# A change to a kernel

A Trainium2 kernel in raw Bass. Each change is traced through the code before it is run; then its result is given, and at the end why.

## The kernel

This version passes the check below. Parts that the changes do not touch are left out, as marked.

~~~python
import numpy as np
import concourse.bass as bass
from concourse import mybir
from contextlib import ExitStack
F32 = mybir.dt.float32
BF16 = mybir.dt.bfloat16
ALU = mybir.AluOpType
ACT = mybir.ActivationFunctionType
X_AXIS = mybir.AxisListType.X
P = 128
# ... lines 11 to 16 stand in the diff
    stack = ExitStack()
    with stack:
        def sb(name, shape, dt=F32):
            return stack.enter_context(nc.sbuf_tensor(name, shape, dt))
        sem = shared.sem
        NP = NB // 2
        X, C, ident, half = shared.X, shared.C, shared.ident, shared.half
# ... lines 24 to 32 left out
        mv = sb("mv", [P, NB, 2])
        vare = sb("vare", [P, NB])
        rstd = sb("rstd", [P, NB])
        xn = sb("xn", [P, 2, 2, T])
# ... lines 37 to 55 left out
        PS = [stack.enter_context(nc.psum_tensor(f"ps{i}", [P, 512], F32)) for i in range(8)]
        sx, sc_, sw = sem("x_in"), sem("ctx_in"), sem("w_in")
        s_id = sem("ident_ready")
        s_mv = sem("mv_ready")
        s_rstd = sem("rstd_ready")
        s_xn = sem("xn_ready")
        s_tp = sem("thetaphi_done")
        s_g = sem("g_done")
        s_tps = sem("thetaphi_sb")
        s_gs = sem("g_sb")
        s_sc = sem("scores_done")
        s_nm = sem("nmax_ready")
        s_ex = sem("exp_done")
# ... lines 69 to 81 left out
        s_h = sem("h_ready")
# ... lines 83 to 85 left out
        s_dv = sem("dve_chain")
# ... lines 87 to 93 left out
        def _(pool):
# ... lines 95 to 98 left out
            pool.affine_select(out=ident[:, :], in_=ident[:, :], compare_op=ALU.not_equal, fill=1.0, base=0,
                               pattern=[[-1, P]], channel_multiplier=1).then_inc(s_id, 1)
# ... lines 101 to 155 left out
            def link(ins):
                n[0] += 1
                ins.then_inc(s_dv, 1)
                dve.wait_ge(s_dv, n[0])
# ... lines 160 to 291 left out
def stage_b(nc, shared, conv_cols, w_qg, w_kv, rw, rot, w_out):
    stack = ExitStack()
    with stack:
        def sb(name, shape, dt=F32):
            return stack.enter_context(nc.sbuf_tensor(name, shape, dt))
        sem = shared.sem
# ... lines 298 to 303 stand in the diff
        wo = sb("b_wo", [P, 2, T])
        rws = sb("b_rw", [P, H, DV, 2])
        rwd = sb("b_rwd", [P, H, DV])
        wtmp = sb("b_wtmp", [P, 2, T])
# ... lines 308 to 311 left out
        mv = sb("b_mv", [P, L, 2])
        vare = sb("b_vare", [P, L])
        rstd = sb("b_rstd", [P, L])
        xn = sb("b_xn", [P, 2, 2, T])
        XT = sb("b_XT", [P, 2, L + 1, P])
# ... lines 317 to 321 left out
        D = sb("b_D", [P, L, H])
# ... lines 323 to 336 left out
        sg = sb("b_sg", [P, L, H])
# ... lines 338 to 341 left out
        S = sb("b_S", [P, 2, L * H])
# ... lines 343 to 350 left out
        on = sb("b_on", [P, 2, 4, T])
        oT = sb("b_oT", [P, 2, 2 * T])
        PS = [stack.enter_context(nc.psum_tensor(f"b_ps{i}", [P, 512], F32)) for i in range(8)]
        s_w, s_cw, s_rw, s_wo, s_tg = sem("b_w_in"), sem("b_cw_in"), sem("b_rw_in"), sem("b_wo_in"), sem("b_trig_in")
        s_lp = sem("b_consts")
        s_wd = sem("b_weights_ready")
        s_mv, s_rstd = sem("b_mv"), sem("b_rstd")
        s_xn, s_t, s_xt, s_y, s_xc, s_p = sem("b_xn"), sem("b_transposed"), sem("b_xT_sb"), sem("b_conv"), sem("b_xc"), sem("b_proj")
        s_qgd, s_kv = sem("b_qgd_sb"), sem("b_kv_sb")
        s_qr, s_kr = sem("b_q_rot"), sem("b_k_rot")
        s_abs, s_sg = sem("b_abs"), sem("b_sig")
# ... lines 362 to 365 left out
        s_dv, s_pl = sem("b_dve_chain"), sem("b_pool_chain")
        block = stack.enter_context(nc.Block())
        @block.sync
        def _(sp):
            sp.dma_start(cw[:, :, :], conv_cols).then_inc(s_cw, 16)
            sp.dma_start(wa[:, :, 0:384], w_qg.rearrange("(c p) n -> p c n", p=P)).then_inc(s_w, 16)
            sp.dma_start(wb[:, :, :], w_kv.rearrange("(c p) n -> p c n", p=P)).then_inc(s_w, 16)
# ... lines 373 to 378 stand in the diff
            def link(ins):
# ... lines 380 to 385 stand in the diff
            pool.memset(half[:, :], -0.5).then_inc(s_lp, 1)
            pool.wait_ge(s_lp, 1)
            pool.wait_ge(s_mv, 1)
            pool.tensor_tensor(rstd[:, :], vare[:, :], half[:, 0:L], ALU.pow).then_inc(s_rstd, 1)
            pool.wait_ge(s_tg, 16)
            def rot_k(g):
                pool.wait_ge(s_kv, 4 * (g + 1))
                ls = slice(4 * g, 4 * g + 4)
                k = KV[:, ls, 0:P]
                cos = trig[:, 0, ls, :].unsqueeze(2).broadcast_to([P, 4, 2 * H, 4])
                sin = trig[:, 1, ls, :].unsqueeze(2).broadcast_to([P, 4, H, 4])
                nsin = trig[:, 2, ls, :].unsqueeze(2).broadcast_to([P, 4, H, 4])
# ... lines 398 to 426 left out
        def _(act):
            for g in range(NG + 1):
# ... lines 429 to 437 left out
                if g > 0:
                    for l in (2 * g - 2, 2 * g - 1):
                        act.wait_ge(s_p, l + 1)
                        bank = PS[2 + 2 * (l % 2)]
# ... lines 442 to 460 left out
            def link(ins):
                n[0] += 1
                ins.then_inc(s_dv, 1)
                dve.wait_ge(s_dv, n[0])
# ... lines 465 to 588 left out
            def transposes(g):
                pe.wait_ge(s_xn, g + 1)
                if g:
                    pe.wait_ge(s_xt, g)
                for c in range(2):
                    for j in range(2):
                        last = nc.tensor.transpose(PS[c][:, j * P:(j + 1) * P], xn[:, g % 2, j, c * P:(c + 1) * P], ident[:, :])
                last.then_inc(s_t, 1)
# ... lines 597 to 629 left out
def stage_c(nc, shared, gamma):
    stack = ExitStack()
    with stack:
        def sb(name, shape, dt=F32):
            return stack.enter_context(nc.sbuf_tensor(name, shape, dt))
        sem = shared.sem
        X, C, ident, half = shared.X, shared.C, shared.ident, shared.half
        H, D = 8, 16
# ... lines 638 to 640 left out
        ROWS = 6 * D
        gam = sb("c_gamma", [P, 1])
        stats = sb("c_stats", [P, NB, 6])
        mv = sb("c_mv", [P, NB, 2])
        vare = sb("c_vare", [P, NB])
        rstd = sb("c_rstd", [P, NB])
        ksp = sb("c_ksp", [P, 3, NB, T], BF16)
# ... lines 648 to 666 stand in the diff
        PM = [stack.enter_context(nc.psum_tensor(f"c_pm{i}", [P, 512], F32)) for i in range(2)]
        PE2 = [stack.enter_context(nc.psum_tensor(f"c_pe{i}", [P, 1024], F32)) for i in range(2)]
        PV = stack.enter_context(nc.psum_tensor("c_pv", [P, 512], F32))
        PZ = stack.enter_context(nc.psum_tensor("c_pz", [P, 512], F32))
        s_gam, s_ks, s_kd, s_kin, s_one, s_ones = sem("c_gamma_in"), sem("c_ksplit"), sem("c_k_stored"), sem("c_k_loaded"), sem("c_ones"), sem("c_one_rows")
        s_mv, s_rstd, s_xn = sem("c_mv"), sem("c_rstd"), sem("c_xn")
# ... lines 673 to 680 left out
        s_s2, s_ex, s_pv, s_ri, s_ret, s_x3 = sem("c_scoresT"), sem("c_exp"), sem("c_pv_done"), sem("c_rinv"), sem("c_ret"), sem("c_x3")
        s_dv, s_pl = sem("c_dve_chain"), sem("c_pool_chain")
        block = stack.enter_context(nc.Block())
        @block.sync
        def _(sp):
# ... lines 686 to 688 left out
            for j, part in enumerate(KPART):
                for hb in range(0, NB, 4):
                    for b in range(hb, hb + 4):
                        sp.dma_start(KS[D * j:D * (j + 1), b, :, :], kd[part, :, b, :].rearrange("(h d) t -> d h t", d=D)).then_inc(s_kin, 16)
            def parts_of_q(b):
                sp.wait_ge(s_q, b + 1)
                sp.dma_start(qd[b].rearrange("j p t -> p j t"), qsp[:, b % 2, :, :]).then_inc(s_qd[b % 2], 16)
                sp.wait_ge(s_qd[b % 2], 16 * (b // 2 + 1))
                if b >= 2:
                    sp.wait_ge(s_s2, 4 * (b - 1))
                for j, part in enumerate(QPART):
                    sp.dma_start(QS[D * j:D * (j + 1), b % 2, :, :], qd[b, part].rearrange("(h d) t -> d h t", d=D)).then_inc(s_qin[b % 2], 16)
            def rows_of_max(b):
                sp.wait_ge(s_ms, b + 1)
                sp.dma_start(md[b], nms[:, b % 2, :, :]).then_inc(s_md, 16)
                sp.wait_ge(s_md, 16 * (b + 1))
# ... lines 705 to 710 stand in the diff
        @block.gpsimd
        def _(pool):
            n = [0]
            def link(ins):
                n[0] += 1
# ... lines 716 to 723 stand in the diff
            pool.memset(VZ[:, :, :, :, :, :], 0.0).then_inc(s_one, 1)
            pool.wait_ge(s_mv, 1)
            pool.tensor_tensor(rstd[:, :], vare[:, :], half[:, 0:NB], ALU.pow).then_inc(s_rstd, 1)
            pool.tensor_copy(ksp[:, 0, :, :], C[:, :, :]).then_inc(s_ks, 1)
            pool.wait_ge(s_ks, 1)
            link(pool.tensor_tensor(kr[:, :, :], C[:, :, :], ksp[:, 0, :, :], ALU.subtract))
            pool.tensor_copy(ksp[:, 1, :, :], kr[:, :, :]).then_inc(s_ks, 1)
            pool.wait_ge(s_ks, 2)
            pool.tensor_tensor(ksp[:, 2, :, :], kr[:, :, :], ksp[:, 1, :, :], ALU.subtract).then_inc(s_ks, 2)
            def split_q(b):
                pool.wait_ge(s_qh, b + 1)
                pool.tensor_tensor(qr[:, b % 2, :], xn[:, b % 2, :], qsp[:, b % 2, 0, :], ALU.subtract).then_inc(s_qr1, 1)
                pool.wait_ge(s_qm, b + 1)
                pool.tensor_tensor(qsp[:, b % 2, 2, :], qr[:, b % 2, :], qsp[:, b % 2, 1, :], ALU.subtract).then_inc(s_q, 1)
            def add(b):
# ... lines 739 to 741 left out
            for b in range(NB):
                if b + 1 < NB:
                    split_q(b + 1)
                if b:
                    add(b - 1)
            add(NB - 1)
        @block.scalar
        def _(act):
            def hi_mid(b):
                act.wait_ge(s_xn, b + 1)
                if b >= 2:
                    act.wait_ge(s_qd[b % 2], 16 * (b // 2))
                nc.scalar.copy(qsp[:, b % 2, 0, :], xn[:, b % 2, :]).then_inc(s_qh, 1)
                act.wait_ge(s_qr1, b + 1)
# ... lines 756 to 762 stand in the diff
                        act.wait_ge(s_pv, b - 1)
                    nc.scalar.activation(pT[:, b % 2, u // 2, 4 * (u % 2):4 * (u % 2) + 4, :], PE2[u % 2][:, :].rearrange("p (h q) -> p h q", h=4),
                                         ACT.Exp, scale=D ** -0.5).then_inc(s_ex, 1)
                if b + 2 < NB:
                    hi_mid(b + 2)
        @block.vector
        def _(dve):
            n = [0]
            def link(ins):
                n[0] += 1
                ins.then_inc(s_dv, 1)
                dve.wait_ge(s_dv, n[0])
            for b in range(NB):
                last = nc.vector.bn_stats(stats[:, b, :], X[:, b, :])
# ... lines 777 to 887 left out
                    max_rows(b + 1)
def stage_d(nc, shared, w_router, router_bias, w_gate, w_up, w_down, out):
    stack = ExitStack()
    with stack:
# ... lines 892 to 984 stand in the diff
            def link(ins):
                n[0] += 1
                ins.then_inc(s_dv, 1)
                dve.wait_ge(s_dv, n[0])
            for b in range(NB):
                last = nc.vector.bn_stats(stats[:, b, :], X[:, b, :])
            link(last)
            for b in range(NB):
# ... lines 993 to 1073 stand in the diff
    stack = ExitStack()
    with stack:
        shared = Shared()
        shared.sem = lambda name: stack.enter_context(nc.semaphore(name))
        shared.X = stack.enter_context(nc.sbuf_tensor("X", [P, NB, T], F32))
# ... lines 1079 to 1086 stand in the diff
    import concourse.bacc as _bacc
    from concourse import mybir as _mybir
    from concourse.bass_utils import run_bass_kernel_spmd as _run
    a = {k: np.asarray(v) for k, v in inputs.items()}
    two = lambda m: np.ascontiguousarray(np.concatenate([m, m], axis=0))
    def own_half(w):
        z = np.zeros_like(w)
        return np.stack([np.concatenate([w, z]), np.concatenate([z, w])], axis=1)
    host = {
# ... lines 1096 to 1098 left out
        "col_consts": np.stack([two(a["L0_xattn_theta_b"]), two(a["L0_xattn_phi_b"]), two(a["L0_xattn_g_b"]), a["L0_xattn_out_b"]], axis=1),
# ... lines 1100 to 1127 left out
~~~

## The check

Each version is built for the chip and then run in the instruction-level simulator with its race detector on. The run must end, and the outputs must be finite and agree with the reference within bounds. A version can fail by a data race, a semaphore race, a deadlock, NaN or inf, wrong values, a read of memory that it has not written, or a refusal by the build. The simulator fills memory that was never written with NaN and refuses most reads of bytes that still belong to an earlier tile.

## Change 1, to the kernel above

~~~diff
--- before.py
+++ after.py
@@ -11,6 +11,9 @@
 NB = 8
 T = 256
 EPS = 1e-5
+N_EXPERT = 64
+OVER_TILES = 32
+N_TILES = N_EXPERT + OVER_TILES
 class Shared:
     pass
 def stage_a(nc, shared, x, ctx_in, theta_wT, phi_wT, g_wT, out_wT2, col_consts, gamma2, beta2):
@@ -298,6 +301,9 @@
         X, ident, half = shared.X, shared.ident, shared.half
         L, H, DK, DV = NB, 16, 8, 16
         NG = L // 2
+        zeros = sb("b_zeros", [P, T])
+        s_z = sem("b_zeros_ready")
+        shared.n_zero_dmas = 6
         cw = sb("b_cw", [P, 2, 2])
         wa = sb("b_wa", [P, 2, 400])
         wb = sb("b_wb", [P, 2, 384])
@@ -373,6 +379,10 @@
             sp.dma_start(rws[:, :, :, :], rw.partition_broadcast(P)).then_inc(s_rw, 16)
             sp.dma_start(trig[:, :, :, :], rot.partition_broadcast(P)).then_inc(s_tg, 16)
             sp.dma_start(wo[:, :, :], w_out.rearrange("(c p) n -> p c n", p=P)).then_inc(s_wo, 16)
+            sp.wait_ge(s_z, 1)
+            per = N_TILES // shared.n_zero_dmas
+            for j in range(shared.n_zero_dmas):
+                sp.dma_start(shared.XG[P * per * j:P * per * (j + 1), :].rearrange("(p t) d -> p t d", p=P), zeros[:, :].unsqueeze(1).broadcast_to([P, per, T])).then_inc(shared.s_zeroed, 16)
         @block.gpsimd
         def _(pool):
             n = [0]
@@ -380,6 +390,8 @@
                 n[0] += 1
                 ins.then_inc(s_pl, 1)
                 pool.wait_ge(s_pl, n[0])
+            pool.memset(zeros[:, :], 0.0).then_inc(s_z, 1)
+            pool.wait_ge(s_z, 1)
             for l in range(L):
                 link(pool.memset(lp1[:, l, :], float(l + 1)))
             link(pool.memset(XT[:, :, 0, :], 0.0))
@@ -648,19 +660,18 @@
         kr = sb("c_kr", [P, NB, T])
         KS = sb("c_KS", [P, NB, H, T], BF16)
         VZ = sb("c_VZ", [P, NB, NC, 2, 4, 32])
-        one3 = sb("c_one3", [3, H * T], BF16)
         OZ = sb("c_OZ", [P, 2, 32])
         xn = sb("c_xn", [P, 2, T])
         qsp = sb("c_qsp", [P, 2, 3, T], BF16)
         qr = sb("c_qr", [P, 2, T])
         QS = sb("c_QS", [P, 2, H, T], BF16)
+        one3 = QS[0:3, 1, :, :].rearrange("p h t -> p (h t)")
         nm = sb("c_nm", [P, 2, H, NC])
         nmr = sb("c_nmr", [16, P])
         nmT = sb("c_nmT", [16, P])
         nms = sb("c_nms", [16, 2, 3, P], BF16)
         pT = sb("c_pT", [P, 2, NC, H, T])
-        rinv = sb("c_rinv", [P, 2, T])
-        ret = sb("c_ret", [P, 2, T])
+        rinv, ret = kr[:, 0:2, :], kr[:, 2:4, :]
         kd = nc.dram_tensor("k_parts", (3, P, NB, T), BF16, kind="Internal").ap()
         md = nc.dram_tensor("max_parts", (NB, 16, 3, P), BF16, kind="Internal").ap()
         qd = nc.dram_tensor("q_parts", (NB, 3, P, T), BF16, kind="Internal").ap()
@@ -705,6 +716,7 @@
                 sp.dma_start(QS[ROWS:ROWS + 3, b % 2, :, :].rearrange("j h (c q) -> j (h c) q", c=NC), md[b].rearrange("r j q -> j r q")).then_inc(s_min[b % 2], 16)
             parts_of_q(0)
             rows_of_max(0)
+            sp.wait_ge(s_ones, 16)
             for b in range(1, NB):
                 parts_of_q(b)
                 rows_of_max(b)
@@ -716,8 +728,8 @@
                 ins.then_inc(s_pl, 1)
                 pool.wait_ge(s_pl, n[0])
             pool.dma_start(gam[:, :], gamma.partition_broadcast(P)).then_inc(s_gam, 16)
-            link(pool.memset(one3[:, :], 1.0))
-            pool.dma_start(KS[ROWS:ROWS + 3, :, :, :].rearrange("j b h t -> j b (h t)"), one3[:, :].unsqueeze(1).broadcast_to([3, NB, H * T])).then_inc(s_ones, 16)
+            link(pool.memset(one3, 1.0))
+            pool.dma_start(KS[ROWS:ROWS + 3, :, :, :].rearrange("j b h t -> j b (h t)"), one3.unsqueeze(1).broadcast_to([3, NB, H * T])).then_inc(s_ones, 16)
             link(pool.memset(OZ[:, :, :], 0.0))
             link(pool.memset(OZ[:, 0, 0:D], 1.0))
             pool.memset(OZ[:, 1, D:2 * D], 1.0).then_inc(s_one, 1)
@@ -756,7 +768,11 @@
                 nc.scalar.copy(qsp[:, b % 2, 1, :], qr[:, b % 2, :]).then_inc(s_qm, 1)
             hi_mid(0)
             hi_mid(1)
-            for b in range(NB):
+            act.wait_ge(shared.s_zeroed, 16 * shared.n_zero_dmas)
+            for b in range(NB):
+                n = shared.w_gate.shape[1] // NB
+                for buf, w in ((shared.WG, shared.w_gate), (shared.WU, shared.w_up)):
+                    act.dma_start(buf[:, :, n * b:n * (b + 1)], w[:, n * b:n * (b + 1)].rearrange("(c p) n -> p c n", p=P)).then_inc(shared.s_wgu, 16)
                 for u in range(4):
                     act.wait_ge(s_s2, 4 * b + u + 1)
                     if b >= 2 and u == 0:
@@ -892,93 +908,206 @@
         def sb(name, shape, dt=F32):
             return stack.enter_context(nc.sbuf_tensor(name, shape, dt))
         sem = shared.sem
-        X, ident, half = shared.X, shared.ident, shared.half
-        E, F, K = 64, 64, 4
+        X, ident, half, WG, WU, XG = shared.X, shared.ident, shared.half, shared.WG, shared.WU, shared.XG
+        E, F, K = N_EXPERT, 64, 4
+        I32, U32 = mybir.dt.int32, mybir.dt.uint32
         FW = w_gate.shape[1]
-        NK = FW // 512
-        EC = FW // F
-        WG = sb("d_WG", [P, 2, FW])
-        WU = sb("d_WU", [P, 2, FW])
+        NG = E // 4
+        NOG = OVER_TILES // 4
+        NSH = (FW - E * F) // P
+        NPAIR = NB * K
         WD = sb("d_WD", [P, FW // P, T])
         wr = sb("d_wr", [P, 2, E])
         bias = sb("d_bias", [P, E])
         iota = sb("d_iota", [P, E])
-        iotai = sb("d_iotai", [P, E], mybir.dt.int32)
+        iotai = sb("d_iotai", [P, E], I32)
+        base_a = sb("d_base_a", [P, E])
+        base_ba = sb("d_base_ba", [P, E])
+        steps = sb("d_steps", [P, 7])
+        tiles_row = sb("d_tiles_row", [1, OVER_TILES])
+        tril = sb("d_tril", [P, P], BF16)
+        ones = sb("d_ones", [P, P], BF16)
+        zero_row = sb("d_zero_row", [P, E])
         stats = sb("d_stats", [P, NB, 6])
         mv = sb("d_mv", [P, NB, 2])
         vare = sb("d_vare", [P, NB])
         rstd = sb("d_rstd", [P, NB])
-        xn = sb("d_xn", [P, T])
-        xT = sb("d_xT", [P, 2, P])
-        lg = sb("d_lg", [P, E])
-        lb = sb("d_lb", [P, E])
-        top = sb("d_top", [P, 8])
-        topi = sb("d_topi", [P, 8], mybir.dt.uint32)
-        topf = sb("d_topf", [P, 8])
-        oh = sb("d_oh", [P, K, E])
-        mask = sb("d_mask", [P, E])
-        nmx = sb("d_nmx", [P, 1])
-        ex = sb("d_ex", [P, E])
-        em = sb("d_em", [P, E])
-        den = sb("d_den", [P, 1])
-        rden = sb("d_rden", [P, 1])
-        comb = sb("d_comb", [P, EC])
-        sg = sb("d_sg", [P, 2, 512])
-        h = sb("d_h", [P, 2, 512])
-        hc = sb("d_hc", [P, 2, 512])
-        hT = sb("d_hT", [P, 2, 512])
+        XN = sb("d_XN", [P, NB, T])
+        XT = sb("d_XT", [P, 2, NB, P])
+        lg = sb("d_lg", [P, NB, E])
+        lb = sb("d_lb", [P, NB, E])
+        top = sb("d_top", [P, NB, 8])
+        topi = sb("d_topi", [P, NB, 8], U32)
+        topf = sb("d_topf", [P, NB, 8])
+        oh = sb("d_oh", [P, NB, K, E], BF16)
+        mask = sb("d_mask", [P, NB, E], BF16)
+        nmx = sb("d_nmx", [P, NB])
+        cnt = sb("d_cnt", [P, E])
+        cmp7 = sb("d_cmp7", [P, 7, E])
+        over = sb("d_over", [P, E])
+        pref = sb("d_pref", [P, E])
+        expf = sb("d_expf", [P, E])
+        dba = sb("d_dba", [P, E])
+        slot = sb("d_slot", [P, NB, E])
+        scr = sb("d_scr", [P, NB, K, E])
+        slotk = sb("d_slotk", [P, NPAIR])
+        slots = sb("d_slots", [P, NPAIR], U32)
+        wk = sb("d_wk", [P, NB, K])
+        den = sb("d_den", [P, NB])
+        rden = sb("d_rden", [P, NB])
+        wt = sb("d_wt", [P, NB, K])
+        eid = sb("d_eid", [1, OVER_TILES + 1])
+        eidi = sb("d_eidi", [1, OVER_TILES + 1], I32)
+        sgs = sb("d_sgs", [P, 2, 512])
+        hs = sb("d_hs", [P, NSH, 512])
+        xg = sb("d_xg", [P, 3, 4, T])
+        xgT = sb("d_xgT", [P, 2, 2, 4, P])
+        sg = sb("d_sg", [P, 2, 2 * P])
+        h = sb("d_h", [P, 2, 2 * P])
+        wdo = sb("d_wdo", [P, 2, T])
+        ysb = XT[:, :, :, :].rearrange("p c (t u) n -> p c t (u n)", u=2)
+        xgo = hs[:, 0:2, :].rearrange("p a (b t) -> p (a b) t", t=T)
+        yso = hs[:, 2:4, :].rearrange("p a (b t) -> p (a b) t", t=T)
+        wgo = sgs[:, 0, :].rearrange("p (c t f) -> p c t f", c=2, f=F)
+        wuo = sgs[:, 1, :].rearrange("p (c t f) -> p c t f", c=2, f=F)
+        YD = nc.dram_tensor("expert_rows_out", (N_TILES * P, T), F32, kind="Internal").ap()
         PS = [stack.enter_context(nc.psum_tensor(f"d_ps{i}", [P, 512], F32)) for i in range(8)]
-        s_w, s_i, s_it, s_mv, s_rstd, s_xn, s_t, s_xt, s_r, s_lg, s_ex, s_comb, s_g, s_u, s_sg, s_h, s_hc, s_ht, s_hts, s_y, s_x4, s_dv, s_out, s_c1 = (sem("d_" + n) for n in
-            ("w", "i", "iota", "mv", "rstd", "xn", "t", "xt", "router", "lg", "ex", "comb", "g", "u", "sg", "h", "hc", "ht", "hts", "y", "x4", "dve_chain", "stored", "ones"))
+        PGATE, PUP, PY, PX = PS[0:2], PS[2:4], PS[4:6], PS[6:8]
+        def sems(*names):
+            return [sem("d_" + n) for n in names]
+        s_w, s_wd, s_const, s_mv, s_rstd, s_xn = sems("w_in", "wd_in", "consts", "mv", "rstd", "xn")
+        s_t, s_xt, s_r, s_mask, s_rank, s_slot = sems("xT_done", "xT_sb", "router", "mask", "rank", "slots")
+        s_lgm, s_ex, s_wt, s_eid, s_sc = sems("lg_minus_max", "exp", "weights", "overflow_experts", "scattered")
+        s_sgu, s_ssg, s_sh, s_sy, s_shx = sems("sh_gate_up", "sh_silu", "sh_hidden", "sh_down", "sh_added")
+        s_xg = sems("xg_in0", "xg_in1", "xg_in2")
+        s_xo, s_px, s_xea, s_xed, s_gu = sems("overflow_in", "xg_transposed", "xgT_act", "xgT_dve", "gate_up")
+        s_sg, s_h, s_py, s_ya, s_yd = sems("silu", "hidden", "down", "y_act", "y_dve")
+        s_yst = sems("y_stored0", "y_stored1")
+        s_yso, = sems("y_overflow_stored")
+        s_yg = sems("y_gathered0", "y_gathered1")
+        s_x4, s_out, s_dv, s_pl = sems("x4", "out_stored", "dve_chain", "pool_chain")
+        ROW0 = E * P
+        wg_v = w_gate.rearrange("(c p) n -> p c n", p=P)
+        wu_v = w_up.rearrange("(c p) n -> p c n", p=P)
         block = stack.enter_context(nc.Block())
         @block.sync
         def _(sp):
             sp.dma_start(wr[:, :, :], w_router.rearrange("(c p) n -> p c n", p=P)).then_inc(s_w, 16)
             sp.dma_start(bias[:, :], router_bias.partition_broadcast(P)).then_inc(s_w, 16)
-            sp.dma_start(WG[:, :, :], w_gate.rearrange("(c p) n -> p c n", p=P)).then_inc(s_w, 16)
-            sp.dma_start(WU[:, :, :], w_up.rearrange("(c p) n -> p c n", p=P)).then_inc(s_w, 16)
-            sp.dma_start(WD[:, :, :], w_down.rearrange("(c p) n -> p c n", p=P)).then_inc(s_w, 16)
+            sp.dma_start(WD[:, E * F // P:, :], w_down[E * F:, :].rearrange("(c p) n -> p c n", p=P)).then_inc(s_w, 16)
+            for q in range(4):
+                n = E * F // P // 4
+                sp.dma_start(WD[:, n * q:n * (q + 1), :], w_down[P * n * q:P * n * (q + 1), :].rearrange("(c p) n -> p c n", p=P)).then_inc(s_wd, 16)
+            sp.wait_ge(s_sc, 16 * NPAIR)
+            for g in range(NG):
+                if g >= 3:
+                    sp.wait_ge(s_px, g - 2)
+                sp.dma_start(xg[:, g % 3, :, :], XG[512 * g:512 * (g + 1), :].rearrange("(t p) d -> p t d", p=P)).then_inc(s_xg[g % 3], 16)
+            sp.wait_ge(s_eid, 1)
+            def load_overflow(i):
+                sp.dma_start(xgo[:, :, :], XG[bass.ds(ROW0 + i * 512, 512), :].rearrange("(t p) d -> p t d", p=P)).then_inc(s_xo, 16)
+                for j in range(4):
+                    e = sp.value_load(eidi[0:1, bass.ds(i * 4 + j, 1)], min_val=0, max_val=E - 1)
+                    sp.dma_start(wgo[:, :, j, :], wg_v[:, :, bass.ds(e * F, F)]).then_inc(s_xo, 16)
+                    sp.dma_start(wuo[:, :, j, :], wu_v[:, :, bass.ds(e * F, F)]).then_inc(s_xo, 16)
+                    sp.dma_start(wdo[64 * (j % 2):64 * (j % 2) + 64, j // 2, :], w_down[bass.ds(e * F, F), :]).then_inc(s_xo, 16)
+            load_overflow(0)
+            n_over = sp.value_load(eidi[0:1, OVER_TILES:OVER_TILES + 1], min_val=0, max_val=OVER_TILES - 1)
+            with sp.Fori(1, NOG) as i:
+                with sp.If(i * 4 < n_over):
+                    sp.wait_ge(s_py, i + NG)
+                    load_overflow(i)
             for b in range(NB):
                 sp.wait_ge(s_x4, b + 1)
                 sp.dma_start(out[b], X[:, b, :]).then_inc(s_out, 16)
             sp.wait_ge(s_out, 16 * NB)
         @block.gpsimd
         def _(pool):
-            pool.iota(iotai[:, :], pattern=[[1, E]], base=0, channel_multiplier=0).then_inc(s_i, 1)
-            pool.memset(comb[:, E:EC], 1.0).then_inc(s_c1, 1)
+            n = [0]
+            def link(ins):
+                n[0] += 1
+                ins.then_inc(s_pl, 1)
+                pool.wait_ge(s_pl, n[0])
+            link(pool.iota(iotai[:, :], pattern=[[1, E]], base=0, channel_multiplier=0))
+            link(pool.tensor_copy(iota[:, :], iotai[:, :]))
+            link(pool.tensor_scalar(base_a[:, :], iota[:, :], float(P), 0.0, ALU.mult, ALU.add))
+            link(pool.tensor_scalar(base_ba[:, :], iota[:, :], -float(P), float(P * (E - 1)), ALU.mult, ALU.add))
+            link(pool.tensor_copy(tiles_row[:, :], iota[0:1, 0:OVER_TILES]))
+            link(pool.tensor_scalar(steps[:, :], iota[:, 1:8], float(P), 0.0, ALU.mult, ALU.add))
+            link(pool.memset(zero_row[:, :], 0.0))
+            link(pool.memset(ones[:, :], 1.0))
+            pool.affine_select(out=tril[:, :], in_=ones[:, :], compare_op=ALU.is_gt, fill=0.0, base=0,
+                               pattern=[[1, P]], channel_multiplier=-1).then_inc(s_const, 1)
             pool.wait_ge(s_mv, 1)
             pool.tensor_tensor(rstd[:, :], vare[:, :], half[:, 0:NB], ALU.pow).then_inc(s_rstd, 1)
-            for b in range(NB):
-                pool.wait_ge(s_comb, b + 1)
-                if b == 0:
-                    pool.wait_ge(s_c1, 1)
-                for k in range(NK):
-                    n = NK * b + k
-                    pool.wait_ge(s_h, n + 1)
-                    if n >= 2:
-                        pool.wait_ge(s_ht, n - 1)
-                    pool.tensor_tensor(hc[:, n % 2, :].rearrange("p (e f) -> p e f", f=F), h[:, n % 2, :].rearrange("p (e f) -> p e f", f=F),
-                                       comb[:, 8 * k:8 * k + 8].unsqueeze(2).broadcast_to([P, 8, F]), ALU.mult).then_inc(s_hc, 1)
+            pool.wait_ge(shared.s_zeroed, 16 * shared.n_zero_dmas)
+            pool.wait_ge(s_xn, NB)
+            for i in range(NPAIR):
+                if i % (NPAIR // 2) == 0:
+                    pool.wait_ge(s_slot, i // (NPAIR // 2) + 1)
+                pool.indirect_dma_start(out=XG[:, :], out_offset=bass.IndirectOffsetOnAxis(ap=slots[:, i:i + 1], axis=0),
+                                        in_=XN[:, i // K, :], in_offset=None).then_inc(s_sc, 16)
+            for g in range(NG):
+                pool.wait_ge(s_ya, g + 1)
+                pool.wait_ge(s_yd, g + 1)
+                pool.dma_start(YD[512 * g:512 * (g + 1), :].rearrange("(t p) d -> p t d", p=P), ysb[:, g % 2, :, :]).then_inc(s_yst[g % 2], 16)
+            pool.wait_ge(s_eid, 1)
+            n_over = pool.value_load(eidi[0:1, OVER_TILES:OVER_TILES + 1], min_val=0, max_val=OVER_TILES - 1)
+            with pool.Fori(0, NOG) as i:
+                with pool.If(i * 4 < n_over):
+                    pool.wait_ge(s_ya, i + (NG + 1))
+                    pool.wait_ge(s_yd, i + (NG + 1))
+                    pool.dma_start(YD[bass.ds(ROW0 + i * 512, 512), :].rearrange("(t p) d -> p t d", p=P), yso[:, :, :]).then_inc(s_yso, 16)
+                    pool.wait_ge(s_yso, i * 16 + 16)
+            pool.wait_ge(s_yst[0], 16 * (NG // 2))
+            pool.wait_ge(s_yst[1], 16 * (NG // 2))
+            for i in range(NPAIR):
+                b, k = i // K, i % K
+                if k == 0 and b >= 2:
+                    pool.wait_ge(s_x4, b - 1)
+                if i == 0:
+                    pool.wait_ge(s_px, NG)
+                pool.indirect_dma_start(out=xg[:, b % 2, k, :], out_offset=None, in_=YD[:, :],
+                                        in_offset=bass.IndirectOffsetOnAxis(ap=slots[:, i:i + 1], axis=0)).then_inc(s_yg[b % 2], 16)
         @block.scalar
         def _(act):
             for b in range(NB):
                 act.wait_ge(s_t, b + 1)
-                nc.scalar.copy(xT[:, :, :], PS[0][:, 0:T].rearrange("p (c t) -> p c t", c=2)).then_inc(s_xt, 1)
-                act.wait_ge(s_lg, b + 1)
-                nc.scalar.activation(ex[:, :], lg[:, :], ACT.Exp, bias=nmx[:, :]).then_inc(s_ex, 1)
-                for k in range(NK + 1):
-                    n = NK * b + k
-                    if k < NK:
-                        act.wait_ge(s_g, n + 1)
-                        if n >= 2:
-                            act.wait_ge(s_h, n - 1)
-                        nc.scalar.activation(sg[:, n % 2, :], PS[2 + 2 * (n % 2)][:, :], ACT.Silu).then_inc(s_sg, 1)
-                    if k:
-                        m = n - 1
-                        act.wait_ge(s_ht, m + 1)
-                        if m >= 2:
-                            act.wait_ge(s_y, m - 1)
-                        nc.scalar.copy(hT[:, m % 2, :], PS[6][:, :]).then_inc(s_hts, 1)
+                nc.scalar.copy(XT[:, :, b, :], (PX[0] if b % 2 == 0 else PY[1])[:, 0:T].rearrange("p (c t) -> p c t", c=2)).then_inc(s_xt, 1)
+            act.wait_ge(s_lgm, 1)
+            nc.scalar.activation(lb[:, :, :], lb[:, :, :], ACT.Exp).then_inc(s_ex, 1)
+            for n in range(2 * NSH):
+                act.wait_ge(s_sgu, n + 1)
+                if n >= 2:
+                    act.wait_ge(s_sh, n - 1)
+                nc.scalar.activation(sgs[:, n % 2, :], PGATE[n % 2][:, :], ACT.Silu).then_inc(s_ssg, 1)
+            for g in range(NG + 1):
+                if g < NG:
+                    act.wait_ge(s_px, g + 1)
+                    if g >= 2:
+                        act.wait_ge(s_gu, g - 1)
+                    nc.scalar.copy(xgT[:, g % 2, 0, :, :], PX[0][:, :].rearrange("p (t n) -> p t n", t=4)).then_inc(s_xea, 1)
+                if g < NG:
+                    act.wait_ge(s_gu, g + 1)
+                    if g >= 2:
+                        act.wait_ge(s_h, g - 1)
+                    nc.scalar.activation(sg[:, g % 2, :], PGATE[g % 2][:, 0:2 * P], ACT.Silu).then_inc(s_sg, 1)
+                if g:
+                    m = g - 1
+                    act.wait_ge(s_py, m + 1)
+                    if m >= 2:
+                        act.wait_ge(s_yst[m % 2], 16 * (m // 2))
+                    nc.scalar.copy(ysb[:, m % 2, 0:4:2, :], PY[0][:, :].rearrange("p (t n) -> p t n", t=2)).then_inc(s_ya, 1)
+            act.wait_ge(s_eid, 1)
+            n_over = act.value_load(eidi[0:1, OVER_TILES:OVER_TILES + 1], min_val=0, max_val=OVER_TILES - 1)
+            with act.Fori(0, NOG) as i:
+                with act.If(i * 4 < n_over):
+                    act.wait_ge(s_px, i + (NG + 1))
+                    nc.scalar.copy(xgT[:, 0, 0, :, :], PX[0][:, :].rearrange("p (t n) -> p t n", t=4)).then_inc(s_xea, 1)
+                    act.wait_ge(s_gu, i + (NG + 1))
+                    nc.scalar.activation(sg[:, 0, :], PGATE[0][:, 0:2 * P], ACT.Silu).then_inc(s_sg, 1)
+                    act.wait_ge(s_py, i + (NG + 1))
+                    nc.scalar.copy(yso[:, 0:4:2, :], PY[0][:, :].rearrange("p (t n) -> p t n", t=2)).then_inc(s_ya, 1)
         @block.vector
         def _(dve):
             n = [0]
@@ -993,81 +1122,225 @@
                 last = nc.vector.bn_aggr(mv[:, b, :], stats[:, b, :])
             link(last)
             nc.vector.tensor_scalar(vare[:, :], mv[:, :, 1], EPS, None, ALU.add).then_inc(s_mv, 1)
-            dve.wait_ge(s_i, 1)
-            link(nc.vector.tensor_copy(iota[:, :], iotai[:, :]))
             dve.wait_ge(s_rstd, 1)
             for b in range(NB):
-                if b:
-                    dve.wait_ge(s_t, b)
-                nc.vector.tensor_scalar(xn[:, :], X[:, b, :], mv[:, b, 0:1], rstd[:, b:b + 1], ALU.subtract, ALU.mult).then_inc(s_xn, 1)
-                dve.wait_ge(s_r, b + 1)
-                if b == 0:
-                    dve.wait_ge(s_w, 80)
-                else:
-                    dve.wait_ge(s_hc, NK * b)
-                link(nc.vector.tensor_copy(lg[:, :], PS[1][:, 0:E]))
-                nc.vector.tensor_reduce(nmx[:, :], lg[:, :], X_AXIS, ALU.max, negate=True).then_inc(s_lg, 1)
-                link(nc.vector.tensor_tensor(lb[:, :], lg[:, :], bias[:, :], ALU.add))
-                link(nc.vector.max(top[:, :], lb[:, :]))
-                link(nc.vector.max_index(topi[:, :], top[:, :], lb[:, :]))
-                link(nc.vector.tensor_copy(topf[:, :], topi[:, :]))
-                link(nc.vector.tensor_tensor(oh[:, :, :], iota[:, :].unsqueeze(1).broadcast_to([P, K, E]), topf[:, 0:K].unsqueeze(2).broadcast_to([P, K, E]), ALU.is_equal))
-                link(nc.vector.reduce_sum(mask[:, :], oh[:, :, :].rearrange("p k e -> p e k"), X_AXIS))
-                dve.wait_ge(s_ex, b + 1)
-                link(nc.vector.tensor_tensor(em[:, :], ex[:, :], mask[:, :], ALU.mult))
-                link(nc.vector.reduce_sum(den[:, :], em[:, :], X_AXIS))
-                link(nc.vector.reciprocal(rden[:, :], den[:, :]))
-                nc.vector.tensor_scalar(comb[:, 0:E], em[:, :], rden[:, :], None, ALU.mult).then_inc(s_comb, 1)
-                for k in range(NK):
-                    m = NK * b + k
-                    dve.wait_ge(s_sg, m + 1)
-                    dve.wait_ge(s_u, m + 1)
+                nc.vector.tensor_scalar(XN[:, b, :], X[:, b, :], mv[:, b, 0:1], rstd[:, b:b + 1], ALU.subtract, ALU.mult).then_inc(s_xn, 1)
+            dve.wait_ge(s_w, 48)
+            dve.wait_ge(s_r, 1)
+            link(nc.vector.tensor_copy(lg[:, :, :], PX[1][:, :].rearrange("p (b e) -> p b e", b=NB)))
+            link(nc.vector.tensor_tensor(lb[:, :, :], lg[:, :, :], bias[:, :].unsqueeze(1).broadcast_to([P, NB, E]), ALU.add))
+            for b in range(NB):
+                last = nc.vector.max(top[:, b, :], lb[:, b, :])
+            link(last)
+            for b in range(NB):
+                last = nc.vector.max_index(topi[:, b, :], top[:, b, :], lb[:, b, :])
+            link(last)
+            link(nc.vector.tensor_copy(topf[:, :, :], topi[:, :, :]))
+            dve.wait_ge(s_const, 1)
+            link(nc.vector.tensor_tensor(oh[:, :, :, :], iota[:, :].unsqueeze(1).unsqueeze(1).broadcast_to([P, NB, K, E]),
+                                         topf[:, :, 0:K].unsqueeze(3).broadcast_to([P, NB, K, E]), ALU.is_equal))
+            with nc.allow_low_precision(reason="counts of 0 and 1"):
+                nc.vector.reduce_sum(mask[:, :, :], oh[:, :, :, :].rearrange("p b k e -> p b e k"), X_AXIS).then_inc(s_mask, 1)
+            link(nc.vector.tensor_reduce(nmx[:, :], lg[:, :, :], X_AXIS, ALU.max, negate=True))
+            nc.vector.tensor_tensor(lb[:, :, :], lg[:, :, :], nmx[:, :].unsqueeze(2).broadcast_to([P, NB, E]), ALU.add).then_inc(s_lgm, 1)
+            dve.wait_ge(s_rank, 1)
+            link(nc.vector.tensor_copy(cnt[:, :], PX[0][:, 0:E]))
+            link(nc.vector.tensor_tensor(cmp7[:, :, :], cnt[:, :].unsqueeze(1).broadcast_to([P, 7, E]), steps[:, :].unsqueeze(2).broadcast_to([P, 7, E]), ALU.is_gt))
+            link(nc.vector.reduce_sum(over[:, :], cmp7[:, :, :].rearrange("p j e -> p e j"), X_AXIS))
+            link(nc.vector.tensor_tensor_scan(pref[:, :], over[:, :], zero_row[:, :], 0.0, ALU.add, ALU.add))
+            link(nc.vector.tensor_tensor(expf[:, :], pref[:, :], over[:, :], ALU.subtract))
+            link(nc.vector.scalar_tensor_tensor(dba[:, :], expf[:, :], float(P), base_ba[:, :], ALU.mult, ALU.add))
+            ge = scr[:, 0:2, :, :].rearrange("p a b e -> p (a b) e")
+            t1 = scr[:, 2:4, :, :].rearrange("p a b e -> p (a b) e")
+            t2 = scr[:, 4:6, :, :].rearrange("p a b e -> p (a b) e")
+            rank = PX[1][:, :].rearrange("p (b e) -> p b e", b=NB)
+            nc.vector.tensor_tensor(t2, rank, base_a[:, :].unsqueeze(1).broadcast_to([P, NB, E]), ALU.add)
+            link(nc.vector.tensor_scalar(ge, rank, float(P), None, ALU.is_ge))
+            link(nc.vector.tensor_tensor(t1, ge, dba[:, :].unsqueeze(1).broadcast_to([P, NB, E]), ALU.mult))
+            link(nc.vector.tensor_tensor(slot[:, :, :], t1, t2, ALU.add))
+            for q in range(2):
+                bs = slice(4 * q, 4 * q + 4)
+                link(nc.vector.tensor_tensor(scr[:, bs, :, :], oh[:, bs, :, :], slot[:, bs, :].unsqueeze(2).broadcast_to([P, 4, K, E]), ALU.mult))
+                link(nc.vector.reduce_sum(slotk[:, 16 * q:16 * q + 16], scr[:, bs, :, :].rearrange("p b k e -> p (b k) e"), X_AXIS))
+                nc.vector.tensor_copy(slots[:, 16 * q:16 * q + 16], slotk[:, 16 * q:16 * q + 16]).then_inc(s_slot, 1)
+            ecmp = scr[0:1, :, :, :].rearrange("p b k e -> p (b k) e")
+            dve.wait_ge(s_slot, 2)
+            link(nc.vector.tensor_tensor(ecmp, pref[0:1, :].unsqueeze(1).broadcast_to([1, OVER_TILES, E]), tiles_row[:, :].unsqueeze(2).broadcast_to([1, OVER_TILES, E]), ALU.is_le))
+            link(nc.vector.reduce_sum(eid[:, 0:OVER_TILES], ecmp, X_AXIS))
+            link(nc.vector.tensor_scalar(eid[:, 0:OVER_TILES], eid[:, 0:OVER_TILES], float(E - 1), None, ALU.min))
+            link(nc.vector.tensor_copy(eid[:, OVER_TILES:OVER_TILES + 1], pref[0:1, E - 1:E]))
+            nc.vector.tensor_copy(eidi[:, :], eid[:, :]).then_inc(s_eid, 1)
+            def shared_hidden(n):
+                dve.wait_ge(s_ssg, n + 1)
+                if n == NSH:
+                    dve.wait_ge(s_sy, 2)
+                nc.vector.tensor_tensor(hs[:, n % NSH, :], PUP[n % 2][:, :], sgs[:, n % 2, :], ALU.mult).then_inc(s_sh, 1)
+            def shared_add(m):
+                dve.wait_ge(s_sy, m + 1)
+                nc.vector.tensor_tensor(X[:, 2 * m:2 * m + 2, :], PY[m % 2][:, :].rearrange("p (b t) -> p b t", b=2), X[:, 2 * m:2 * m + 2, :], ALU.add).then_inc(s_shx, 1)
+            for n_ in range(NSH):
+                shared_hidden(n_)
+            dve.wait_ge(s_ex, 1)
+            dve.wait_ge(s_eid, 1)
+            link(nc.vector.tensor_tensor(scr[:, :, :, :], oh[:, :, :, :], lb[:, :, :].unsqueeze(2).broadcast_to([P, NB, K, E]), ALU.mult))
+            link(nc.vector.reduce_sum(wk[:, :, :].rearrange("p b k -> p (b k)"), scr[:, :, :, :].rearrange("p b k e -> p (b k) e"), X_AXIS))
+            link(nc.vector.reduce_sum(den[:, :], wk[:, :, :], X_AXIS))
+            link(nc.vector.reciprocal(rden[:, :], den[:, :]))
+            nc.vector.tensor_tensor(wt[:, :, :], wk[:, :, :], rden[:, :].unsqueeze(2).broadcast_to([P, NB, K]), ALU.mult).then_inc(s_wt, 1)
+            shared_add(0)
+            shared_add(1)
+            for n_ in range(NSH, 2 * NSH):
+                shared_hidden(n_)
+            shared_add(2)
+            shared_add(3)
+            for g in range(NG + 1):
+                if g < NG:
+                    dve.wait_ge(s_px, g + 1)
+                    if g >= 2:
+                        dve.wait_ge(s_gu, g - 1)
+                    nc.vector.tensor_copy(xgT[:, g % 2, 1, :, :], PX[1][:, :].rearrange("p (t n) -> p t n", t=4)).then_inc(s_xed, 1)
+                if g < NG:
+                    dve.wait_ge(s_sg, g + 1)
+                    if g >= 2:
+                        dve.wait_ge(s_py, g - 1)
+                    nc.vector.tensor_tensor(h[:, g % 2, :], PUP[g % 2][:, 0:2 * P], sg[:, g % 2, :], ALU.mult).then_inc(s_h, 1)
+                if g:
+                    m = g - 1
+                    dve.wait_ge(s_py, m + 1)
                     if m >= 2:
-                        dve.wait_ge(s_hc, m - 1)
-                    nc.vector.tensor_tensor(h[:, m % 2, :], PS[3 + 2 * (m % 2)][:, :], sg[:, m % 2, :], ALU.mult).then_inc(s_h, 1)
-                dve.wait_ge(s_y, NK * (b + 1))
-                nc.vector.tensor_tensor(X[:, b, :], PS[7][:, 0:T], X[:, b, :], ALU.add).then_inc(s_x4, 1)
+                        dve.wait_ge(s_yst[m % 2], 16 * (m // 2))
+                    nc.vector.tensor_copy(ysb[:, m % 2, 1:4:2, :], PY[1][:, :].rearrange("p (t n) -> p t n", t=2)).then_inc(s_yd, 1)
+            n_over = dve.value_load(eidi[0:1, OVER_TILES:OVER_TILES + 1], min_val=0, max_val=OVER_TILES - 1)
+            with dve.Fori(0, NOG) as i:
+                with dve.If(i * 4 < n_over):
+                    dve.wait_ge(s_px, i + (NG + 1))
+                    nc.vector.tensor_copy(xgT[:, 0, 1, :, :], PX[1][:, :].rearrange("p (t n) -> p t n", t=4)).then_inc(s_xed, 1)
+                    dve.wait_ge(s_sg, i + (NG + 1))
+                    nc.vector.tensor_tensor(h[:, 0, :], PUP[0][:, 0:2 * P], sg[:, 0, :], ALU.mult).then_inc(s_h, 1)
+                    dve.wait_ge(s_py, i + (NG + 1))
+                    nc.vector.tensor_copy(yso[:, 1:4:2, :], PY[1][:, :].rearrange("p (t n) -> p t n", t=2)).then_inc(s_yd, 1)
+            for b in range(NB):
+                dve.wait_ge(s_yg[b % 2], 16 * K * (b // 2 + 1))
+                for k in range(K):
+                    ins = nc.vector.scalar_tensor_tensor(X[:, b, :], xg[:, b % 2, k, :], wt[:, b, k:k + 1], X[:, b, :], ALU.mult, ALU.add)
+                    if k < K - 1:
+                        link(ins)
+                ins.then_inc(s_x4, 1)
         @block.tensor
         def _(pe):
-            pe.wait_ge(s_w, 80)
-            def down(m):
-                k = m % NK
-                pe.wait_ge(s_hc, m + 1)
-                if m:
-                    pe.wait_ge(s_hts, m)
-                for j in range(4):
-                    last = nc.tensor.transpose(PS[6][:, j * P:(j + 1) * P], hc[:, m % 2, j * P:(j + 1) * P], ident[:, :])
-                last.then_inc(s_ht, 1)
-                pe.wait_ge(s_hts, m + 1)
-                if k == 0 and m:
-                    pe.wait_ge(s_x4, m // NK)
-                for j in range(4):
-                    last = nc.tensor.matmul(PS[7][:, 0:T], hT[:, m % 2, j * P:(j + 1) * P], WD[:, 4 * k + j, :], start=(k == 0 and j == 0), stop=(k == NK - 1 and j == 3))
-                last.then_inc(s_y, 1)
             for b in range(NB):
                 pe.wait_ge(s_xn, b + 1)
+                if b >= 2:
+                    pe.wait_ge(s_xt, b - 1)
+                bank = PX[0] if b % 2 == 0 else PY[1]
                 for c in range(2):
-                    last = nc.tensor.transpose(PS[0][:, c * P:(c + 1) * P], xn[:, c * P:(c + 1) * P], ident[:, :])
+                    last = nc.tensor.transpose(bank[:, c * P:(c + 1) * P], XN[:, b, c * P:(c + 1) * P], ident[:, :])
                 last.then_inc(s_t, 1)
-                pe.wait_ge(s_xt, b + 1)
+                if b == 0:
+                    pe.wait_ge(s_w, 48)
                 if b:
-                    pe.wait_ge(s_lg, b)
+                    pe.wait_ge(s_xt, b)
+                    for c in range(2):
+                        nc.tensor.matmul(PX[1][:, E * (b - 1):E * b], XT[:, c, b - 1, :], wr[:, c, :], start=(c == 0), stop=(c == 1))
+            pe.wait_ge(s_xt, NB)
+            for c in range(2):
+                last = nc.tensor.matmul(PX[1][:, E * (NB - 1):E * NB], XT[:, c, NB - 1, :], wr[:, c, :], start=(c == 0), stop=(c == 1))
+            last.then_inc(s_r, 1)
+            def shared_gate_up(n):
+                tg, fc = n // NSH, n % NSH
+                if n >= 2:
+                    pe.wait_ge(s_sh, n - 1)
+                for bank, w in ((PGATE, WG), (PUP, WU)):
+                    for c in range(2):
+                        last = nc.tensor.matmul(bank[n % 2][:, :], w[:, c, E * F + P * fc:E * F + P * (fc + 1)],
+                                                XT[:, c, 4 * tg:4 * tg + 4, :], start=(c == 0), stop=(c == 1))
+                last.then_inc(s_sgu, 1)
+            def shared_down(m):
+                pe.wait_ge(s_sh, NSH * (m // 2 + 1))
+                if m >= 2:
+                    pe.wait_ge(s_shx, m - 1)
+                for j in range(2):
+                    b = 2 * m + j
+                    for fc in range(NSH):
+                        last = nc.tensor.matmul(PY[m % 2][:, j * T:(j + 1) * T], hs[:, fc, (b % 4) * P:(b % 4 + 1) * P], WD[:, E * F // P + fc, :],
+                                                start=(fc == 0), stop=(fc == NSH - 1))
+                last.then_inc(s_sy, 1)
+            pe.wait_ge(shared.s_wgu, 2 * 16 * NB)
+            shared_gate_up(0)
+            shared_gate_up(1)
+            pe.wait_ge(s_mask, 1)
+            nc.tensor.matmul(PX[1][:, :], tril[:, :], mask[:, :, :], start=True, stop=False)
+            for b in range(NB - 1):
+                nc.tensor.matmul(PX[1][:, E * (b + 1):], ones[:, :], mask[:, b, :].unsqueeze(1).broadcast_to([P, NB - 1 - b, E]), start=False, stop=(b == NB - 2))
+            for b in range(NB):
+                last = nc.tensor.matmul(PX[0][:, 0:E], ones[:, :], mask[:, b, :], start=(b == 0), stop=(b == NB - 1))
+            last.then_inc(s_rank, 1)
+            for n in range(2, NSH):
+                shared_gate_up(n)
+            shared_down(0)
+            shared_down(1)
+            for n in range(NSH, 2 * NSH):
+                shared_gate_up(n)
+            shared_down(2)
+            shared_down(3)
+            def transposes(src):
                 for c in range(2):
-                    last = nc.tensor.matmul(PS[1][:, 0:E], xT[:, c, :], wr[:, c, :], start=(c == 0), stop=(c == 1))
-                last.then_inc(s_r, 1)
-                for k in range(NK):
-                    m = NK * b + k
-                    if m >= 2:
-                        pe.wait_ge(s_h, m - 1)
-                    for c in range(2):
-                        last = nc.tensor.matmul(PS[2 + 2 * (m % 2)][:, :], xT[:, c, :], WG[:, c, 512 * k:512 * (k + 1)], start=(c == 0), stop=(c == 1))
-                    last.then_inc(s_g, 1)
-                    for c in range(2):
-                        last = nc.tensor.matmul(PS[3 + 2 * (m % 2)][:, :], xT[:, c, :], WU[:, c, 512 * k:512 * (k + 1)], start=(c == 0), stop=(c == 1))
-                    last.then_inc(s_u, 1)
-                    if k:
-                        down(m - 1)
-                down(NK * b + NK - 1)
+                    for t in range(4):
+                        last = nc.tensor.transpose(PX[c][:, t * P:(t + 1) * P], src[:, t, c * P:(c + 1) * P], ident[:, :])
+                last.then_inc(s_px, 1)
+            def gate_up(slot, wg, wu):
+                for bank, w in ((PGATE[slot], wg), (PUP[slot], wu)):
+                    for j in range(2):
+                        for c in range(2):
+                            for s in range(2):
+                                last = nc.tensor.matmul(bank[64 * s:64 * s + 64, j * P:(j + 1) * P], w(c, 2 * j + s), xgT[:, slot, c, 2 * j + s, :],
+                                                        start=(c == 0), stop=(c == 1))
+                last.then_inc(s_gu, 1)
+            def down(slot, wd):
+                for j in range(2):
+                    for s in range(2):
+                        last = nc.tensor.matmul(PY[s][:, j * T:(j + 1) * T], h[64 * s:64 * s + 64, slot, j * P:(j + 1) * P], wd(j, s), start=True, stop=True)
+                last.then_inc(s_py, 1)
+            def first_half(g):
+                pe.wait_ge(s_xg[g % 3], 16 * (g // 3 + 1))
+                if g:
+                    pe.wait_ge(s_xea, g)
+                    pe.wait_ge(s_xed, g)
+                transposes(xg[:, g % 3, :, :])
+            first_half(0)
+            pe.wait_ge(s_shx, 4)
+            pe.wait_ge(s_sh, 2 * NSH)
+            for g in range(NG):
+                pe.wait_ge(s_xea, g + 1)
+                pe.wait_ge(s_xed, g + 1)
+                if g >= 2:
+                    pe.wait_ge(s_h, g - 1)
+                gate_up(g % 2, lambda c, t: WG[:, c, F * (4 * g + t):F * (4 * g + t + 1)], lambda c, t: WU[:, c, F * (4 * g + t):F * (4 * g + t + 1)])
+                if g + 1 < NG:
+                    first_half(g + 1)
+                pe.wait_ge(s_h, g + 1)
+                if g == 0:
+                    pe.wait_ge(s_wd, 64)
+                else:
+                    pe.wait_ge(s_ya, g)
+                    pe.wait_ge(s_yd, g)
+                down(g % 2, lambda j, s: WD[64 * s:64 * s + 64, 2 * g + j, :])
+            pe.wait_ge(s_eid, 1)
+            n_over = pe.value_load(eidi[0:1, OVER_TILES:OVER_TILES + 1], min_val=0, max_val=OVER_TILES - 1)
+            with pe.Fori(0, NOG) as i:
+                with pe.If(i * 4 < n_over):
+                    pe.wait_ge(s_xo, i * (13 * 16) + 13 * 16)
+                    pe.wait_ge(s_xea, i + NG)
+                    pe.wait_ge(s_xed, i + NG)
+                    transposes(xgo)
+                    pe.wait_ge(s_xea, i + (NG + 1))
+                    pe.wait_ge(s_xed, i + (NG + 1))
+                    pe.wait_ge(s_h, i + NG)
+                    gate_up(0, lambda c, t: wgo[:, c, t, :], lambda c, t: wuo[:, c, t, :])
+                    pe.wait_ge(s_h, i + (NG + 1))
+                    pe.wait_ge(s_ya, i + NG)
+                    pe.wait_ge(s_yd, i + NG)
+                    down(0, lambda j, s: wdo[64 * s:64 * s + 64, j, :])
 def build(nc, x, ctx_in, theta_wT, phi_wT, g_wT, out_wT2, col_consts, gamma2, beta2,
           conv_cols, w_qg, w_kv, rw, rot, w_out, gamma,
           w_router, router_bias, w_gate, w_up, w_down, out):
@@ -1079,8 +1352,14 @@
         shared.C = stack.enter_context(nc.sbuf_tensor("C", [P, NB, T], F32))
         shared.ident = stack.enter_context(nc.sbuf_tensor("ident", [P, P], F32))
         shared.half = stack.enter_context(nc.sbuf_tensor("half", [P, 64], F32))
+        shared.XG = nc.dram_tensor("expert_rows_in", (N_TILES * P, T), F32, kind="Internal").ap()
+        shared.s_wgu = shared.sem("wgu_in")
+        shared.s_zeroed = shared.sem("expert_rows_zeroed")
+        shared.w_gate, shared.w_up = w_gate, w_up
         stage_a(nc, shared, x, ctx_in, theta_wT, phi_wT, g_wT, out_wT2, col_consts, gamma2, beta2)
         stage_b(nc, shared, conv_cols, w_qg, w_kv, rw, rot, w_out)
+        shared.WG = stack.enter_context(nc.sbuf_tensor("WG", [P, 2, w_gate.shape[1]], F32))
+        shared.WU = stack.enter_context(nc.sbuf_tensor("WU", [P, 2, w_up.shape[1]], F32))
         stage_c(nc, shared, gamma)
         stage_d(nc, shared, w_router, router_bias, w_gate, w_up, w_down, out)
 def kernel(**inputs):
~~~

### Trace

1. The diff, in order.
- Constants: N_TILES = 96.
- Stage b: `zeros`, `s_z`, six DMAs from `zeros` into DRAM `XG`, which raise `s_zeroed`.
- Stage c: `one3` becomes a view of `QS[0:3, 1]`; `rinv`, `ret` become views of `kr`. SP waits on `s_ones`. ACT waits on `s_zeroed` and loads WG and WU.
- Stage d: dense experts give way to rank, scatter to XG, 16 groups of 4 experts, dynamic overflow groups, and a gather from YD.
- Build: XG, `s_wgu`, `s_zeroed`; WG and WU allocated after stage b.

2. Zeroing. The Pool memset raises `s_z` and SP waits 1. per = 96 // 6 = 16, so j=0 covers rows 0..2047 and j=5 covers 10240..12287, all 12288 rows. `s_zeroed` ends at 96. Can a later stage overwrite `zeros` while these DMAs read it? `zeros` is the first tensor of stage b, and WG takes the same start once stage b is freed. WG's only stage c writers are ACT's DMAs, behind `act.wait_ge(shared.s_zeroed, 16 * shared.n_zero_dmas)`. That line closes it.

3. Stage c aliases. `one3` is filled on Pool (link), then read by the DMA raising `s_ones`. The first other write of QS slot 1 is SP's `parts_of_q(1)`, after `sp.wait_ge(s_ones, 16)`. `kr` is last read by the subtraction that raises `s_ks` by 2, whose output is a K part; the consumer lines of `s_ks` and of `rinv` are left out. A reciprocal of the sums needs scores from the loaded K parts, so the printed data flow places it later.

4. Space in stage c, from T=256 and NC=2. FW is not printed, but w_gate with 64 experts and NSH=4 gives 4608, so WG+WU = 73728. X, C, ident, half: 17152. ksp 12288, kr 8192, KS 32768, VZ 16384, OZ 256, xn 2048, qsp 3072, qr 2048, QS 8192, nm 128, nmr and nmT 1024, nms 1536, pT 32768 make 120704. The small ones are 324. Total 211908, against about 212,800, about what the Trainium skill's SBUF page gives as usable. It fits by about 900 bytes.

5. Space in stage d: persistent 17152 + WG, WU, WD 110592 = 127744. Constants 2716, statistics 320, routing tensors with XN and XT 40552, and sgs, hs, xg, xgT, sg, h, wdo 38912. Total 210244, which fits. PS takes eight banks.

6. Router. Transposes alternate PX[0] and PY[1], with `s_xt >= b-1` for reuse. Logits fill PX[1] columns 0..511, each group closed before the next starts. DVE copies them after `s_r`. The rank matmul starts over the full bank after `s_mask`, which follows that copy; later batches add with start=False. PX[0] counts come after `s_xt >= 8`.

7. Slot arithmetic. `tril[p, j]` is 1 for j > p, so as stationary it gives the count of earlier tokens. Rank below 128 gives 128e + rank. Otherwise the slot is rank + 128·expf + 8064, which equals 8192 + 128·expf + (rank - 128). At most 31 overflow tiles follow from 4096 pairs, so rows stay below 12288. `pref <= t` counts to the owning expert, clipped to 63. No slot repeats, so the scatters name distinct rows.

8. Scratch. ge, t1, t2 use scr blocks 0..5; t2 is unlinked but older than linked ge on the same queue. The q=0 product overwrites blocks 0..3 after the linked `slot`. `slots` halves raise `s_slot` to 1 and 2, which Pool awaits at i=0 and i=16.

9. Scatter and load. Pool waits `s_zeroed` 96 and `s_xn` 8. SP waits `s_sc` 512, the full total. xg slots: g=3 waits `s_px >= 1`, g=15 waits 13. Each `s_xg` is consumed before its slot's next increment.

10. Shared expert. n=0,1 free; n=2 waits `s_sh` 1; DVE at n=4 waits `s_sy` 2 before overwriting hs[0]. PE down(0) needs `s_sh` 4, down(2) needs 8 and `s_shx` 1. ACT exp waits `s_lgm`, raised before DVE waits `s_rank`; no cycle.

11. Main groups. g=0: gate_up after `s_xea` 1, `s_xed` 1. Its two 64-partition outputs share a bank but lie in different quadrants, which the skill's PSUM page treats as independent. down sends row half s to PY[s], so different row tiles use different banks. WD chunk 2g+j with partition 64s is expert 4g+2j+s. g=8: `s_h >= 7` frees slot 0, `s_ya >= 8` frees PY[0]. g=15: down waits `s_ya` 15, which ACT raises in iteration 15 after its silu. ysb overlays XT, whose last reader precedes `s_py` 1; slot reuse waits `s_yst`. No cycle.

12. Overflow aliases. xgo and yso lie on hs, wgo and wuo on sgs. load_overflow(0) follows `s_px` 13, which PE raises after `s_sh` 8 and `s_shx` 4. That closes the WAR. With n_over = 0 every engine skips its body.

13. Overflow, two trips. Trip 0: Pool waits `s_ya` 17 and `s_yd` 17 and stores yso. Does anything hold trip 1's write of yso until that store has read it? ACT waits `s_py, i + (NG + 1)` = 18; PE needs `s_xo` 416, `s_ya` 17, `s_yd` 17; SP needs `s_py` 17. Only Pool waits on `s_yso`. The write and the store are unordered, a race whenever n_over > 4. For n_over of 4 or fewer only trip 0 runs. The mean load is 64 tokens per expert against 128 places, so five overflow tiles need a strongly skewed router.

14. Gather. Pool waits both `s_yst` 128, the overflow stores, and `s_px` 16 before reusing xg. b=2 waits `s_x4` 1. DVE waits 64 on each slot's first use, 256 on the last. X already holds the shared add, ordered through PE's `s_shx` and the later `s_px`.

15. Weighing. No fault is certain on every run. The one real hole is yso reuse in the second overflow trip, dependent on routing data the lines do not show. The riskiest access met always is WG's load over `zeros`, closed by ACT's wait on `s_zeroed`. A pass is the likelier forecast, with a data race as the alternative.

Verdict before the run: it passes the check (chance of passing: 72 in 100).

### Result

The version failed with a data race.

~~~text
RaceCondition: Single-core race (core 0)
WRITE(d_hs) without proper synchronization with prior op READ(d_hs) that updates d_y_overflow_stored to 16, but this WRITE only waited on d_y_overflow_stored >= 0. The prior op is SDMA packets on SWDGE queue 0 (qPoolDynamic) engines 0,1,2,3,4,5,6,7,8,9,10,11,12,13,14,15 (#50 on engine 0).
Prior Instruction I-2951 :  PL DMACopy out=[dt.float32@expert_rows_out_set:R[Pool_tmp_2949][[256, 128], [32768, 4], [1, 256]], R64[Pool_bcreg1_lo:Pool_bcreg1_hi]] in=[dt.float32@d_hs_set+1024:[[2048, 128], [256, 4], [1, 256]], R64[Pool_bcreg1_lo:Pool_bcreg1_hi]] queue=qPoolDynamic mode=Copy oob_is_err=True cce_op=AluOpType.bypass single_packet=False ant_dge_precooked=False  update:S[d_y_overflow_stored]+=16
Current Instruction I-3579 : DVE TensorCopy wait:S[d_down]>=R[DVE_tmp_3572] out=[dt.float32@d_hs_set+1280:[[2048, 128], [512, 2], [1, 256]]] in=[dt.float32@d_ps5_set:[[512, 128], [1, 512]]]  update:S[d_y_dve]++1
~~~

## Trying a fix

Step 13 found this fault. I-2951 is Pool's `yso` store, which raises `s_yso` to 16; I-3579 is DVE's `yso` copy, an alias of `hs`, whose own wait is only on `s_py`. ACT's `yso` copy has the same hole, so each needs `s_yso` at 16 per earlier trip.

~~~diff
--- before.py
+++ after.py
@@ -1108,4 +1108,5 @@
                     nc.scalar.activation(sg[:, 0, :], PGATE[0][:, 0:2 * P], ACT.Silu).then_inc(s_sg, 1)
                     act.wait_ge(s_py, i + (NG + 1))
+                    act.wait_ge(s_yso, i * 16)
                     nc.scalar.copy(yso[:, 0:4:2, :], PY[0][:, :].rearrange("p (t n) -> p t n", t=2)).then_inc(s_ya, 1)
         @block.vector
@@ -1219,4 +1220,5 @@
                     nc.vector.tensor_tensor(h[:, 0, :], PUP[0][:, 0:2 * P], sg[:, 0, :], ALU.mult).then_inc(s_h, 1)
                     dve.wait_ge(s_py, i + (NG + 1))
+                    dve.wait_ge(s_yso, i * 16)
                     nc.vector.tensor_copy(yso[:, 1:4:2, :], PY[1][:, :].rearrange("p (t n) -> p t n", t=2)).then_inc(s_yd, 1)
             for b in range(NB):
~~~

Trip 0 asks for 0 and trip 1 for 16, the full count of the one earlier store, so both halves of `yso` are free when rewritten. No cycle arises: store i-1 needs only the `s_ya` and `s_yd` increments of trip i-1. Store i is issued after both new waits of trip i, so its increment cannot race with them. No space is added. The remaining risk is a fault in the gather that the early stop hid. Chance of passing: 88 in 100.

The patched version passed the check.

The pass confirms that, with both waits in, no race is reported; neither wait was tested alone, and the patched version was not run on a chip. It cures the fault and gives up one overlap: a trip's `yso` copies no longer run beside the previous store. The forecast's "needs only" is too narrow: from the second store on, Pool has also waited `s_yso` for the store before. No cycle follows.

## Why change 1 failed

The Trainium skill's DMA page gives the deciding rule: judged by its semaphore, a DMA is known to be done with its buffer only at the full count, not at an intermediate value. Nothing protected these lines before the change, which brought in `yso` and the overflow trips.

A chip is exposed too: a late store would send trip 1's rows to trip 0's places in YD. Loads and matmuls lie between, so a collision there may be rare; not run.

The trace in hindsight. Step 13 named the unordered pair and had the right counts. It then added "five overflow tiles need a strongly skewed router", and step 15 turned that into a pass. The mean of 64 tokens per expert was used as if it bounded single experts. `n_over` is the last entry of `pref`, the running sum of `over` across all 64 experts, and a few loaded ones are enough to reach five tiles. Nothing printed bounds `n_over` at 4: the change provides `OVER_TILES = 32`, `NOG` = 8 groups, and a body in every engine written for repeated trips. The reported write belongs to a trip after the first, so the failing run did get there. An unordered pair in code built to repeat should have been ranked above a guess about the inputs. Step 15's "No fault is certain on every run" was no reason to forecast a pass.

To carry over. When a change adds a runtime loop that reuses one staging buffer for a DMA store, check that each engine's refill is ordered, by its own wait or through another engine's, after the full semaphore count of the last store that reads the buffer, and do not dismiss the second trip on an average over data that the code does not bound.
